# A change to a kernel

A Trainium2 kernel in raw Bass. Each change is traced through the code before it is run; then its result is given, and at the end why.

## The inputs

From the reference program:

~~~python
kernel_name = 'mk_prb_d1_jaxref_r2_836a6c'
~~~

The reference program's inputs, by name, type and shape:

~~~text
L0_attn_x: float32 [8, 1024, 512]
L0_attn_time_decay: float32 [16, 1]
L0_attn_time_first: float32 [16, 1]
L0_attn_time_mix: float32 [1, 1, 512]
L0_attn_Wk: float32 [512, 512]
L0_attn_Wv: float32 [512, 512]
L0_attn_Wr: float32 [512, 512]
L0_attn_Wo: float32 [512, 512]
L0_ffn_weight: float32 [512, 512]
L0_ffn_ln_gamma: float32 [512]
L0_ffn_ln_beta: float32 [512]
~~~

## The kernel

This version passes the check below. Parts that the changes do not touch are left out, as marked.

~~~python
from contextlib import ExitStack
import math
import concourse.bass as bass
from concourse import mybir
F32 = mybir.dt.float32
F32R = mybir.dt.float32r
ALU = mybir.AluOpType
ACT = mybir.ActivationFunctionType
AX = mybir.AxisListType
P = 128
TILE = 512
LN_EPS = 1e-5
FFN_LN_EPS = 1e-3
FFN_EPS = 1e-5
QB = 128.0
K_CLAMP = 60.0
K_EPS = 1e-16
POOL_CHUNKS, ACT_CHUNKS = (0, 1), (2, 3)
ROUND = 1.5 * 2.0 ** 23
SLOT_KINDS = ["ffn_own0", "ffn_other0", "mix_own1", "ffn_own1", "ffn_other1", "mix_next0"]
SLOTS = [(kind, ch) for kind in SLOT_KINDS for ch in range(4)]
SLOT_KINDS_B = ["ffn_other0", "ffn_own0", "mix_own1", "ffn_other1", "ffn_own1", "mix_next0"]
SLOTS_B = [(kind, ch) for kind in SLOT_KINDS_B for ch in range(4)]
STATS_ORDER = ["other0", "own1", "other1", "next0"]
FFN_AFTER = {4: "other0", 9: "own0", 16: "other1", 21: "own1"}
FFN_TILES = ["other0", "own0", "other1", "own1"]
RING = 4
BANK_USES = {"A": ["attn0", "attn1"],
             "B": ["other0", "attn0", "other1", "attn1"]}
ATTN0_AFTER = 12
def mixed_decay_kernel(nc, x, constants, weights, Wf, out):
    B, T, C = x.shape
    CH = C // P
    Q = TILE // P
    HALF = B // 2
    assert (CH, Q, T // TILE, 2 * HALF) == (4, 4, 2, B)
    CHUNKS = 2 * CH
    GROUPS = 3 * CHUNKS
    x_t = x.rearrange("b (t q p) c -> b t p q c", q=Q, p=P)
    out_t = out.rearrange("b (t q p) c -> b t p q c", q=Q, p=P)
    scratch = nc.dram_tensor("attn_scratch", (HALF, T, C), F32, kind="Internal").ap()
    scratch_t = scratch.rearrange("b (t q p) c -> b t p q c", q=Q, p=P)
    ffn_in = nc.dram_tensor("ffn_input", (B, 2, CH, P, TILE), F32, kind="Internal").ap()
    inv_row = nc.dram_tensor("mix_over_ffn", (HALF, 2, TILE), F32, kind="Internal").ap()
    with ExitStack() as ctx:
        def sb(name, shape, dt=F32, align=32):
            return ctx.enter_context(nc.sbuf_tensor(name, shape, dt, align_bytes=align))
        def sem(name):
            return ctx.enter_context(nc.semaphore(name))
        bnst = sb("bn_stats", [P, Q, 6])
        mv = sb("mean_var", [P, 2, Q, 2])
        st = sb("stat_work", [P, 6, Q])
        own = sb("own_stats", [P, 2, 4, Q])
        names = ["k", "v", "r", "o"]
        WH = {n: sb(f"w{n}_hi", [P, CH, C], F32R) for n in names}
        WL = {n: sb(f"w{n}_lo", [P, CH, C], F32R) for n in names}
        WQ = sb("w_ternary", [P, CH, C], F32R)
        X = [sb(f"x{t}", [P, Q, C]) for t in range(2)]
        XN = sb("normed", [P, Q, C])
        ZA = sb("other", [P, Q, C])
        ZB = sb("parked", [P, Q, C])
        U = sb("evacuated", [P, RING, TILE])
        WS = sb("shifted_part", [P, 2, TILE])
        XH = [sb(f"xm_hi{t}", [P, CH, TILE], F32R) for t in range(2)]
        XL = [sb(f"xm_lo{t}", [P, CH, TILE], F32R) for t in range(2)]
        AH = sb("ffn_hi", [P, CH, TILE], F32R)
        AL = sb("ffn_lo", [P, CH, TILE], F32R)
        KV = sb("k_and_kv", [P, 2, 2, TILE])
        E = sb("gate", [P, 2, TILE])
        RH = sb("rwkv_hi", [P, CH, TILE], F32R)
        RL = sb("rwkv_lo", [P, CH, TILE], F32R)
        BC = sb("mix_over_ffn_row", [P, TILE])
        S = sb("scans", [P, 2, TILE + 1])
        PLAIN = ZB
        ident = sb("ident", [P, P], F32, 64)
        cst = sb("constants", [P, 5 * CH])
        tmx, gam, bet, decay, first = (cst[:, i * CH:(i + 1) * CH] for i in range(5))
# ... lines 78 to 80 left out
        half_neg = sb("minus_half", [P, Q])
        half_pos = sb("half", [P, Q])
        inv = sb("mix_over_ffn_stat", [P, 2, Q])
        gamb = sb("gamma_beta", [P, CH])
        betb = sb("beta_beta", [P, CH])
        oth = sb("other_stats", [P, 4, Q])
        am = sb("absmax", [P, 4 * CH])
# ... lines 88 to 92 left out
        KVR = ctx.enter_context(nc.psum_tensor("kvr", [P, 3, TILE], F32))
        OUT = ctx.enter_context(nc.psum_tensor("out_banks", [P, Q, C], F32))
        TB = ctx.enter_context(nc.psum_tensor("transposed", [P, TILE], F32))
# ... lines 96 to 100 left out
        s_plain = [sem(f"plain_input_stored{ch}") for ch in range(CH)]
        s_inv = [sem(f"row_stored{t}") for t in range(2)]
        s_bc = sem("row_loaded")
        s_mix = sem("mix_input_loaded")
        s_fld = [sem(f"ffn_input_loaded{ch}") for ch in range(CH)]
        s_park = sem("parked_loaded")
        s_parkst = sem("parked_stored")
# ... lines 108 to 110 left out
        pe_t = sem("pe_slots")
# ... lines 112 to 117 left out
        act_xn = sem("act_normed")
# ... lines 119 to 124 left out
        act_u = sem("act_evacuated")
        act_h = sem("act_hi")
        act_c = sem("act_constants")
        dve_c = sem("dve_constants")
        dve_w = sem("dve_w_lo")
        dve_q = sem("dve_quantise")
        dve_min = sem("dve_k_clamped")
# ... lines 132 to 137 left out
        dve_x = sem("dve_mixed_or_clipped")
        dve_lo = sem("dve_lo")
# ... lines 140 to 145 left out
        pool_step = sem("pool_steps")
        pool_inv = sem("pool_row")
        pool_v = sem("pool_mix_input")
        dve_past = sem("dve_past_wait")
        pool_past = sem("pool_past_wait")
        pool_xn = sem("pool_normed")
        pool_za = sem("pool_other_normed")
        pool_sum = sem("pool_weight_sum")
        pool_max = sem("pool_gamma")
        STEPS, MIX_STEPS, OTHER_STEPS = 9, 3, 3
        CREDIT = 1
        BANKS = 4
        def slots_before(b, ph, n):
            return n if ph == "P" else CH + len(SLOTS) * b + n
        def ffn_stores_before(b, n):
            return 2 * b + sum(kind.startswith("ffn_own") for kind, _ in SLOTS[n % RING:n:RING])
        def mixes_before(b, n):
            return 2 * CH * (b - HALF) + sum(kind.startswith("mix") for kind, _ in SLOTS_B[:n])
        def splits_before(b, ph, n):
            if ph == "P":
                return n
            if ph == "A":
                return CH + 2 * CH * b + sum(kind.startswith("mix") for kind, _ in SLOTS[:n])
            return CH + 2 * CH * HALF + len(SLOTS) * (b - HALF) + n
        def is_split(ph, n):
            return ph != "A" or SLOTS[n][0].startswith("mix")
        def slot_of(ph, n):
            return ("mix_next0", n) if ph == "P" else (SLOTS_B if ph == "B" else SLOTS)[n]
        def first_slot(kind, ph="A"):
            return (SLOTS_B if ph == "B" else SLOTS).index((kind, 0))
        def normed_count(b, ph, kind):
            if ph == "A":
                return 4 * b + [k for k in SLOT_KINDS if "other" not in k].index(kind) + 1
            return 4 * HALF + 2 * (b - HALF) + ["mix_own1", "mix_next0"].index(kind) + 1
        def stats_number(b, ph, tile):
            if ph == "A":
                return 4 * b + STATS_ORDER.index(tile) + 1
            return 4 * HALF + 2 * (b - HALF) + ["own1", "next0"].index(tile) + 1
        def stats_place(ph, tile):
            return stats_number(0 if ph == "A" else HALF, ph, tile) % 2
        def steps_before(i, ph):
            return STEPS * i if ph == "A" else STEPS * 4 * HALF + MIX_STEPS * (i - 4 * HALF)
        def bank_use(b, ph, what):
            before = Q * BANK_USES[ph].index(what)
            if ph == "A":
                return 2 * Q * b + before
            return 2 * Q * HALF + 4 * Q * (b - HALF) + before
        def slot_ahead(g, is_last):
            return None if is_last and SLOTS[g][0] == "mix_next0" else g
        def ahead_of_part2(n):
            return n is not None and (n + 1 == len(SLOTS) or "mix" in SLOTS[n][0] or "mix" in SLOTS[n + 1][0])
        def shifted(ph, n):
            if ph == "A":
                return (WS[:, 0, :], WS[:, 1, :], BC[:, :], WS[:, 0, :])[n % CH]
            return E[:, n % 2, :] if ph == "P" and n > 1 else WS[:, n % 2, :]
        first_banks = [TB[:, :]] + [KVR[:, i, :] for i in range(3)]
        def slot_bank(ph, n):
            if ph == "P":
                return first_banks[n]
            return OUT[:, Q - 1, :] if (n % 2 == 0) == (n > ATTN0_AFTER) else TB[:, :]
        RAW = {"k": ZB[:, :, :], "v": X[1][:, :, :], "r": KV[:, :, :, :].rearrange("p a b n -> p (a b) n"),
# ... lines 207 to 209 left out
        def _(sp):
            def load_weight(n):
                i = names.index(n)
                sp.dma_start(RAW[n], weights[i].rearrange("(i p) c -> p i c", p=P)).then_inc(s_w[i], 16)
# ... lines 214 to 218 left out
            sp.dma_start(ZA[:, :, :], x_t[HALF, 0]).then_inc(s_oth, 16)
            sp.wait_ge(dve_w, CH)
            load_weight("o")
            sp.wait_ge(dve_w, 2 * CH)
            sp.dma_start(X[1][:, :, :], x_t[0, 1]).then_inc(s_x[1], 16)
            def store_ffn_input(b, n):
                kind, ch = SLOTS[n]
                bb = b + HALF if "other" in kind else b
                sp.wait_ge(act_u, slots_before(b, "A", n) + 1)
                if "other" in kind:
                    sp.dma_start(ffn_in[bb, int(kind[-1]), ch], PLAIN[:, ch, :]).then_inc(s_plain[ch], 16)
                else:
                    sp.dma_start(ffn_in[bb, int(kind[-1]), ch], U[:, n % RING, :]).then_inc(s_fst[n % RING], 16)
            def store_row(b, t):
                sp.wait_ge(pool_inv, 2 * b + t + 1)
                sp.dma_start(inv_row[b, t].rearrange("(q p) -> p q", p=P), inv[:, t, :],
                             allow_slow_non_contiguous=True).then_inc(s_inv[t], 16)
            def load_mix_input(b, t):
                sp.dma_start(XN[:, :, :], ffn_in[b, t].rearrange("c p n -> p c n")).then_inc(s_mix, 16)
                sp.dma_start(BC[:, :], inv_row[b - HALF, t].rearrange("(o n) -> o n", o=1)
                             .to_broadcast([P, TILE])).then_inc(s_bc, 16)
            def batch_a(b, is_last=False):
                for n in range(7):
                    store_ffn_input(b, n)
                sp.wait_ge(pe_t, slots_before(b, "A", first_slot("ffn_other0") + CH))
                sp.dma_start(ZA[:, :, :], x_t[b + HALF, 1]).then_inc(s_oth, 16)
                store_ffn_input(b, 7)
                store_row(b, 0)
                store_ffn_input(b, 12)
                sp.wait_ge(dve_out, BANKS + bank_use(b, "A", "attn0") + Q)
                sp.dma_start(scratch_t[b, 0], X[0][:, :, :]).then_inc(s_xst[0], 16)
                store_ffn_input(b, 13)
                sp.wait_ge(s_xst[0], 16 * b + 16)
                sp.dma_start(X[0][:, :, :], x_t[b + 1, 0]).then_inc(s_x[0], 16)
                for n in range(14, 19):
                    store_ffn_input(b, n)
                if not is_last:
                    sp.wait_ge(pe_t, slots_before(b, "A", first_slot("ffn_other1") + CH))
                    sp.dma_start(ZA[:, :, :], x_t[b + HALF + 1, 0]).then_inc(s_oth, 16)
                store_ffn_input(b, 19)
                store_row(b, 1)
                if is_last:
                    for r in range(RING):
                        sp.wait_ge(s_fst[r], 16 * 2 * HALF)
                        sp.wait_ge(s_plain[r], 16 * 2 * HALF)
                    sp.dma_start(ZB[:, :, :], Wf.rearrange("(i p) c -> p i c", p=P)).then_inc(s_w[4], 16)
                    for t in range(2):
                        sp.wait_ge(s_inv[t], 16 * HALF + 16)
                    sp.wait_ge(pe_t, slots_before(b, "A", first_slot("ffn_other1") + CH))
                    for ch in range(CH):
                        sp.dma_start(ZA[:, ch, :], ffn_in[0, 0, ch]).then_inc(s_fld[ch], 16)
                    sp.wait_ge(pe_t, slots_before(b, "A", len(SLOTS)))
                    sp.wait_ge(dve_x, splits_before(b, "A", len(SLOTS)) - 1)
                    load_mix_input(HALF, 1)
                sp.wait_ge(dve_out, BANKS + bank_use(b, "A", "attn1") + Q)
                sp.dma_start(scratch_t[b, 1], X[1][:, :, :]).then_inc(s_xst[1], 16)
                if is_last:
                    for ch in range(CH):
                        load_ffn_input(HALF, "own0", ch)
                        if ch == 0:
                            load_parked()
                sp.wait_ge(s_xst[1], 16 * b + 16)
                sp.dma_start(X[1][:, :, :], x_t[b + 1, 1]).then_inc(s_x[1], 16)
# ... lines 282 to 339 left out
        def _(pe):
# ... lines 341 to 343 left out
            def transpose_slot(b, ph, n, src):
# ... lines 345 to 349 left out
                last.then_inc(pe_t, 1)
            pe.wait_ge(pool_id, 2)
            for normed in (pool_xn, act_xn):
                pe.wait_ge(normed, CREDIT)
            for m in range(CH):
                transpose_slot(0, "P", m, XN)
            pe.wait_ge(dve_w, CH)
            pe.wait_ge(dve_x, 2)
            def slot(b, ph, n):
                kind, ch = slot_of(ph, n)
                pe.wait_ge(act_u, slots_before(b, ph, n) - (n not in (0, ATTN0_AFTER + 1)))
                if n == 1:
                    pe.wait_ge(dve_out, BANKS + bank_use(b, ph, "attn0"))
                if n == ATTN0_AFTER + 2:
                    pe.wait_ge(dve_out, BANKS + bank_use(b, ph, "attn1"))
                if n % CH == 0:
                    if "other" in kind:
                        for normed in (pool_za, act_za):
                            pe.wait_ge(normed, 2 * b + int(kind[-1]) + 1)
                    else:
                        for normed in (pool_xn, act_xn):
# ... lines 371 to 410 left out
                own_tile = what.startswith("own")
                first_bank = bank_use(b, "B", f"attn{what[-1]}" if own_tile else what)
# ... lines 413 to 427 left out
            def batch(b, ph, is_last=False, is_first=False):
                for g in range(GROUPS):
                    n = slot_ahead(g, is_last)
                    if ph == "B":
                        n = None
                    late = g == ATTN0_AFTER or (is_first and g < 2 * CH)
                    if late and n is not None:
                        project(b, ph, g)
                        slot(b, ph, n)
                    else:
                        if n is not None:
                            slot(b, ph, n)
                        project(b, ph, g)
                    if ph == "B" and g in FFN_AFTER:
                        ffn_out(b, FFN_AFTER[g])
                    if g == ATTN0_AFTER:
                        attn_out(b, ph, 0)
                attn_out(b, ph, 1)
# ... lines 446 to 452 left out
        def _(act):
            nc.scalar.preload_act_table_set("natural_log_exp_and_others")
            act.sem_inc(act_k, CREDIT)
            act.sem_inc(act_r, CREDIT)
            def evacuate(b, ph, n):
                kind, ch = slot_of(ph, n)
                bank = slot_bank(ph, n)
                m = slots_before(b, ph, n)
                mix = kind.startswith("mix")
                if ph != "B":
                    act.wait_ge(pe_t, m + 1)
                act.wait_ge(dve_lo, m + 1)
                if mix and ph != "P":
                    act.wait_ge(dve_x, splits_before(b, ph, n) - (1 if ph == "B" else 2 if n % CH else 0))
                r = n % RING
                if ph == "A":
                    act.wait_ge(s_fst[r], 16 * ffn_stores_before(b, n))
                if mix and ph == "B":
                    act.wait_ge(pool_v, mixes_before(b, n) + 1)
                    nc.scalar.activation(WS[:, n % 2, :], U[:, r, :], ACT.Copy,
                                         scale=tmx1[:, ch:ch + 1]).then_inc(act_u, 1)
                elif mix:
                    if ph != "P":
                        nc.scalar.activation(U[:, r, :], bank, ACT.Copy, scale=tmx[:, ch:ch + 1])
                    nc.scalar.activation(shifted(ph, n), bank, ACT.Copy,
                                         scale=tmx1[:, ch:ch + 1]).then_inc(act_u, 1)
                elif ph == "A":
                    if "other" in kind:
                        act.wait_ge(dve_w, 4 * CH)
                        act.wait_ge(s_plain[ch], 16 * (2 * b + int(kind[-1])))
                        nc.scalar.activation(PLAIN[:, ch, :], bank, ACT.Copy)
                    nc.scalar.activation(U[:, r, :], bank, ACT.Identity, bias=bet[:, ch:ch + 1],
                                         scale=gam[:, ch:ch + 1]).then_inc(act_u, 1)
                else:
                    act.wait_ge(s_fld[ch], 16 * (CH * (b - HALF) + FFN_TILES.index(kind[4:]) + 1))
                    if "other" in kind:
                        nc.scalar.activation(U[:, r, :], ZA[:, ch, :], ACT.Copy,
                                             scale=sc[:, 2:3]).then_inc(act_u, 1)
                    else:
                        nc.scalar.activation(U[:, r, :], ZA[:, ch, :], ACT.Identity, bias=betb[:, ch:ch + 1],
                                             scale=gamb[:, ch:ch + 1]).then_inc(act_u, 1)
            def high_part(b, ph, n):
                kind, ch = slot_of(ph, n)
                if not is_split(ph, n):
                    return
                act.wait_ge(dve_x, splits_before(b, ph, n) + 1)
                if kind.startswith("mix"):
                    t = int(kind[-1])
                    if kind == "mix_own1":
                        act.wait_ge(pe_g, CREDIT + GROUPS * b)
                    elif ph != "P":
                        act.wait_ge(pe_g, CREDIT + GROUPS * b + GROUPS // 2)
                    dst = XH[t][:, ch, :]
                else:
                    t = kind[-1]
                    if kind.startswith("ffn_own") and ch == CH - 1:
                        act.wait_ge(pe_out, bank_use(b, ph, f"other{t}") + Q)
                    else:
                        before = {"ffn_other0": 0, "ffn_own0": CH, "ffn_other1": 2 * CH - 1,
                                  "ffn_own1": 3 * CH - 1}[kind]
                        act.wait_ge(pe_ah, (4 * CH - 2) * (b - HALF) + before + ch + 1)
                    dst = AH[:, ch, :]
                nc.scalar.activation(dst, U[:, n % RING, :], ACT.Copy).then_inc(act_h, 1)
            def normalise(b, ph, kind):
                t = int(kind[-1])
                if "other" in kind:
                    tile, dst, src, stats = f"other{t}", ZA, ZA, oth
                else:
                    tile, dst, src, stats = ("own1" if t else "next0"), XN, X[t], own[:, t]
                ffn = kind.startswith("ffn")
                i = 4 * b if kind == "ffn_own0" else stats_number(b, ph, tile)
                act.wait_ge(pool_step, STEPS + steps_before(i, ph) + (OTHER_STEPS if "other" in kind else STEPS if ffn else MIX_STEPS))
                for q in ACT_CHUNKS:
                    last = nc.scalar.activation(dst[:, q, :], src[:, q, :], ACT.Identity,
                                                bias=stats[:, 2 * ffn + 1, q:q + 1],
                                                scale=stats[:, 2 * ffn, q:q + 1])
                last.then_inc(act_za if "other" in kind else act_xn, 1)
            NORMALISE_AT = {2: "ffn_other0", 6: "mix_own1", 14: "ffn_other1", 18: "mix_next0"}
            def weight_hi(n):
                act.wait_ge(s_w[names.index(n)], 16)
                for ch in range(CH):
                    nc.scalar.activation(WH[n][:, ch, :], RAW[n][:, ch, :], ACT.Copy).then_inc(hi_w[n], 1)
# ... lines 535 to 547 left out
                evacuate(0, "P", m)
            for m in range(CH):
                high_part(0, "P", m)
            act.wait_ge(pool_step, STEPS + STEPS)
            for q in ACT_CHUNKS:
                last = nc.scalar.activation(XN[:, q, :], X[0][:, q, :], ACT.Identity,
                                            bias=own[:, 0, 3, q:q + 1], scale=own[:, 0, 2, q:q + 1])
            last.then_inc(act_xn, 1)
            weight_hi("r")
            act.wait_ge(dve_w, 3 * CH)
            def exp_k(b, c):
                act.wait_ge(pe_g, CREDIT + GROUPS * b + 3 * c + 1)
                act.wait_ge(dve_rl, CHUNKS * b + c + 1)
                nc.scalar.activation(KV[:, c % 2, 0, :], KVR[:, 0, :], ACT.Exp).then_inc(act_k, 1)
            def exp_r(b, c):
                act.wait_ge(pe_g, CREDIT + GROUPS * b + 3 * c + 3)
                nc.scalar.activation(E[:, c % 2, :], KVR[:, 2, :], ACT.Exp, scale=-1.0).then_inc(act_r, 1)
                act.wait_ge(act_r, CREDIT + CHUNKS * b + c + 1)
                nc.scalar.activation(E[:, c % 2, :], E[:, c % 2, :], ACT.Ln, bias=one_c[:, :]).then_inc(act_le, 1)
# ... lines 567 to 585 left out
            def batch(b, ph, is_last=False, last_a=False):
                last = None
                for g in range(GROUPS):
                    c, m = divmod(g, 3)
                    n = slot_ahead(g, is_last)
                    part1_first = ahead_of_part2(n)
                    if part1_first:
                        evacuate(b, ph, n)
                    hurry = ph == "A" and g == GROUPS - 1
                    wait_one = ph == "A" and g == ATTN0_AFTER - 3
                    if ph == "A" and g == ATTN0_AFTER - 2:
                        high_part(b, ph, last - 1)
                    if last is not None and not hurry and not wait_one:
                        high_part(b, ph, last)
                    if n is not None and not part1_first:
                        evacuate(b, ph, n)
                    last = n
                    if ph == "A" and g in NORMALISE_AT:
                        normalise(b, ph, NORMALISE_AT[g])
                    if m == 0:
                        exp_k(b, c)
                        if c:
                            ln_sums(b, c - 1)
                            if c == CH:
                                quotient(b, c - 1)
                                rwkv_hi(b, ph, c - 1)
                    elif m == 1 and c and c != CH:
                        quotient(b, c - 1)
                    elif m == 2:
                        if c and c != CH and not hurry:
                            rwkv_hi(b, ph, c - 1)
                        if g == ATTN0_AFTER - 1:
                            high_part(b, ph, last)
                            last = None
                            if ph == "A":
                                normalise(b, ph, "ffn_own1")
                        exp_r(b, c)
                ln_sums(b, CHUNKS - 1)
                if ph == "A":
                    rwkv_hi(b, ph, CHUNKS - 2)
                elif last is not None:
                    high_part(b, ph, last)
                quotient(b, CHUNKS - 1)
                rwkv_hi(b, ph, CHUNKS - 1)
                if ph == "A":
                    for n in (len(SLOTS) - 2, len(SLOTS) - 1):
                        high_part(b, ph, n)
                if last_a:
                    act.wait_ge(dve_q, 3)
                    for i in range(CH):
                        nc.scalar.activation(WQ[:, i, :], ZB[:, i, :], ACT.Sign,
                                             bias=round_c[:, :]).then_inc(act_q, 1)
                elif ph == "A":
                    normalise(b + 1, ph, "ffn_own0")
            with act.Fori(0, HALF - 1) as b:
                batch(b, "A")
            batch(HALF - 1, "A", last_a=True)
# ... lines 643 to 647 left out
        def _(dve):
            V = nc.vector
# ... lines 650 to 678 left out
                if tile == "next0":
# ... lines 680 to 683 left out
                elif tile == "own1":
# ... lines 685 to 802 left out
            def add_out(b, ph, what, banks=None):
                use = bank_use(b, ph, what)
                t = int(what[-1])
                if what.startswith("attn"):
                    tile = X[t]
                    for normed in (pool_xn, act_xn):
                        dve.wait_ge(normed, CREDIT + (4 * HALF if ph == "B" else normed_count(b, ph, f"ffn_own{t}")))
                    if ph == "B":
                        dve.wait_ge(s_x[t], 16 * (b + t))
                else:
# ... lines 813 to 817 left out
            STATS_AT = {4: "own1", 16: "next0"}
            ADDS_AT = {5: [("other0", [0])], 6: [("other0", [1])], 7: [("other0", [2, 3])],
# ... lines 820 to 913 left out
            tile_stats(0, "A", "other0", False)
# ... lines 915 to 922 left out
        def _(pool):
            G = nc.gpsimd
            pool.sem_inc(pool_step, STEPS)
            for t in range(2):
                pool.sem_inc(s_inv[t], 16)
            G.memset(ident[:, :], 0.0).then_inc(pool_id, 1)
            pool.wait_ge(pool_id, 1)
            G.affine_select(out=ident[:, :], in_=ident[:, :], compare_op=ALU.not_equal, fill=1.0, base=0,
                            pattern=[[-1, P]], channel_multiplier=1).then_inc(pool_id, 1)
            def step(i, ph, k, instruction):
                instruction.then_inc(pool_step, 1)
                pool.wait_ge(pool_step, STEPS + steps_before(i, ph) + k)
                pool.sem_inc(pool_past, 1)
            def mix_scale(i, ph, r, dst):
                mean, var = mv[:, r, :, 0], mv[:, r, :, 1]
                pool.wait_ge(dve_mv, i + 1)
                pool.sem_inc(pool_past, 1)
                G.tensor_scalar(st[:, 5, :], mean, -1.0, 0.0, ALU.mult, ALU.add)
                step(i, ph, 1, G.tensor_scalar(st[:, 0, :], var, 1.0, LN_EPS, ALU.mult, ALU.add))
                step(i, ph, 2, G.tensor_tensor(dst[:, 0, :], st[:, 0, :], half_neg[:, :], ALU.pow))
                step(i, ph, 3, G.tensor_tensor(dst[:, 1, :], st[:, 5, :], dst[:, 0, :], ALU.mult))
            def ffn_scale(i, r, dst):
                var = mv[:, r, :, 1]
                step(i, "A", 4, G.tensor_tensor(st[:, 1, :], var, dst[:, 0, :], ALU.mult))
                step(i, "A", 5, G.tensor_tensor(st[:, 2, :], st[:, 1, :], dst[:, 0, :], ALU.mult))
                step(i, "A", 6, G.tensor_scalar(st[:, 3, :], st[:, 2, :], 1.0, FFN_LN_EPS, ALU.mult, ALU.add))
                step(i, "A", 7, G.tensor_tensor(st[:, 4, :], st[:, 3, :], half_neg[:, :], ALU.pow))
                step(i, "A", 8, G.tensor_tensor(dst[:, 2, :], st[:, 4, :], dst[:, 0, :], ALU.mult))
                step(i, "A", STEPS, G.tensor_tensor(dst[:, 3, :], st[:, 5, :], dst[:, 2, :], ALU.mult))
            def normalise(dst, src, stats, ffn, done, chunks=POOL_CHUNKS):
                pool.sem_inc(pool_past, 1)
                for q in chunks:
                    last = G.tensor_scalar(dst[:, q, :], src[:, q, :], stats[:, 2 * ffn, q:q + 1],
                                           stats[:, 2 * ffn + 1, q:q + 1], ALU.mult, ALU.add)
                last.then_inc(done, 1)
            pool.wait_ge(dve_c, 1)
            mix_scale(0, "A", 0, own[:, 0])
            normalise(XN, X[0], own[:, 0], 0, pool_xn)
            ffn_scale(0, 0, own[:, 0])
            pool.wait_ge(pe_t, CH)
            normalise(XN, X[0], own[:, 0], 1, pool_xn)
            pool.wait_ge(s_w[1], 16)
            for ch in range(CH):
                G.tensor_copy(WH["v"][:, ch, :], RAW["v"][:, ch, :]).then_inc(hi_w["v"], 1)
            pool.wait_ge(s_w[3], 16)
            for ch in range(CH):
                G.tensor_copy(WH["o"][:, ch, :], RAW["o"][:, ch, :]).then_inc(hi_w["o"], 1)
            def call(b, tile):
                return stats_number(b, "A", tile), stats_place("A", tile)
            def mix_call(b, ph, tile):
                return stats_number(b, ph, tile), ph, stats_place(ph, tile)
            def other(b, tile):
                i, r = call(b, tile)
                t = int(tile[-1])
                mean, var = mv[:, r, :, 0], mv[:, r, :, 1]
                pool.wait_ge(dve_mv, i + 1)
                pool.sem_inc(pool_past, 1)
                G.tensor_scalar(st[:, 5, :], mean, -1.0, 0.0, ALU.mult, ALU.add)
                step(i, "A", 1, G.tensor_scalar(st[:, 0, :], var, 1.0 + FFN_LN_EPS, LN_EPS * FFN_LN_EPS, ALU.mult,
                                                ALU.add))
                step(i, "A", 2, G.tensor_tensor(oth[:, 2, :], st[:, 0, :], half_neg[:, :], ALU.pow))
                step(i, "A", OTHER_STEPS, G.tensor_tensor(oth[:, 3, :], st[:, 5, :], oth[:, 2, :], ALU.mult))
                normalise(ZA, ZA, oth, 1, pool_za)
                step(i, "A", 4, G.tensor_scalar(st[:, 1, :], var, 1.0, LN_EPS, ALU.mult, ALU.add))
                step(i, "A", 5, G.tensor_tensor(st[:, 2, :], st[:, 1, :], half_neg[:, :], ALU.pow))
                step(i, "A", 6, G.tensor_tensor(st[:, 3, :], st[:, 0, :], half_pos[:, :], ALU.pow))
                pool.wait_ge(s_inv[t], 16 * b + 16)
                G.tensor_tensor(inv[:, t, :], st[:, 3, :], st[:, 2, :], ALU.mult).then_inc(pool_inv, 1)
                pool.sem_inc(pool_step, STEPS - 6)
            def batch_a(b, is_last=False):
                mix_scale(*mix_call(b, "A", "own1"), own[:, 1])
                pool.wait_ge(pe_t, slots_before(b, "A", first_slot("ffn_own0") + CH))
                normalise(XN, X[1], own[:, 1], 0, pool_xn)
                ffn_scale(*call(b, "own1"), own[:, 1])
                pool.wait_ge(pe_t, slots_before(b, "A", first_slot("mix_own1") + CH))
                normalise(XN, X[1], own[:, 1], 1, pool_xn)
                other(b, "other1")
                mix_scale(*mix_call(b, "A", "next0"), own[:, 0])
                pool.wait_ge(pe_t, slots_before(b, "A", first_slot("ffn_own1") + CH))
                normalise(XN, X[0], own[:, 0], 0, pool_xn)
                if not is_last:
                    ffn_scale(*call(b, "next0"), own[:, 0])
                    pool.wait_ge(pe_t, slots_before(b, "A", len(SLOTS)))
                    normalise(XN, X[0], own[:, 0], 1, pool_xn)
                    other(b + 1, "other0")
            def mix_input(b, n):
                kind, ch = SLOTS_B[n]
                tile = 2 * (b - HALF) + (kind == "mix_next0") + 1
                if ch == 0:
                    pool.wait_ge(s_mix, 16 * tile)
                    pool.wait_ge(s_bc, 16 * tile)
                pool.wait_ge(dve_lo, slots_before(b, "B", n) + 1)
                G.tensor_tensor(U[:, n % RING, :], XN[:, ch, :], BC[:, :], ALU.mult).then_inc(pool_v, 1)
# ... lines 1016 to 1030 left out
_X, _WEIGHTS, _FFN = "L0_attn_x", ["L0_attn_Wk", "L0_attn_Wv", "L0_attn_Wr", "L0_attn_Wo"], "L0_ffn_weight"
def kernel(**inputs):
# ... lines 1033 to 1037 left out
    C = x.shape[2]
# ... lines 1039 to 1047 left out
    args = [nc.dram_tensor(n, a.shape, mybir.dt.from_np(a.dtype), kind="ExternalInput").ap()
            for n, a in arrays.items()]
    result = nc.dram_tensor("out", x.shape, F32, kind="ExternalOutput").ap()
# ... lines 1051 to 1054 left out
~~~

## The check

Each version is built for the chip and then run in the instruction-level simulator with its race detector on. The run must end, and the outputs must be finite and agree with the reference within bounds. A version can fail by a data race, a semaphore race, a deadlock, NaN or inf, wrong values, a read of memory that it has not written, or a refusal by the build. The simulator fills memory that was never written with NaN and refuses most reads of bytes that still belong to an earlier tile. The race detector takes semaphore waits and drains, with what follows from them, as order. Queue order serves between TensorE's matmuls and transposes, except in the row-tile case below; on another engine it does not order a compute instruction's write after an earlier compute instruction's read, whatever the distance. It also counts as data races, when nothing orders them, two engines on one PSUM bank and 32-partition quadrant, reads included; two matmuls from different row tiles of one tiling mode into one bank and quadrant; and two Pool instructions in which different Q7 cores both read or both write the same 16 partitions, the cores being counted from each operand's start partition. A wait on an engine's compute instruction covers its earlier compute instructions. Most reads of SBUF or PSUM bytes last written under another tensor's name are refused, padding included.

## Change 1, to the kernel above

~~~diff
--- before.py
+++ after.py
@@ -25,6 +25,7 @@
 FFN_AFTER = {4: "other0", 9: "own0", 16: "other1", 21: "own1"}
 FFN_TILES = ["other0", "own0", "other1", "own1"]
 RING = 4
+FFN_ROOM = 176640
 BANK_USES = {"A": ["attn0", "attn1"],
              "B": ["other0", "attn0", "other1", "attn1"]}
 ATTN0_AFTER = 12
@@ -42,6 +43,7 @@
     scratch_t = scratch.rearrange("b (t q p) c -> b t p q c", q=Q, p=P)
     ffn_in = nc.dram_tensor("ffn_input", (B, 2, CH, P, TILE), F32, kind="Internal").ap()
     inv_row = nc.dram_tensor("mix_over_ffn", (HALF, 2, TILE), F32, kind="Internal").ap()
+    ratio_row = nc.dram_tensor("ffn_over_mix", (HALF, 2, TILE), F32, kind="Internal").ap()
     with ExitStack() as ctx:
         def sb(name, shape, dt=F32, align=32):
             return ctx.enter_context(nc.sbuf_tensor(name, shape, dt, align_bytes=align))
@@ -65,6 +67,8 @@
         XL = [sb(f"xm_lo{t}", [P, CH, TILE], F32R) for t in range(2)]
         AH = sb("ffn_hi", [P, CH, TILE], F32R)
         AL = sb("ffn_lo", [P, CH, TILE], F32R)
+        Y = nc.alloc_sbuf_tensor_at("own_normed", [P, CH, TILE], F32, offset=FFN_ROOM)
+        RROW = nc.alloc_sbuf_tensor_at("ffn_over_mix_rows", [P, 2, TILE], F32, offset=FFN_ROOM + 4 * CH * TILE)
         KV = sb("k_and_kv", [P, 2, 2, TILE])
         E = sb("gate", [P, 2, TILE])
         RH = sb("rwkv_hi", [P, CH, TILE], F32R)
@@ -81,6 +85,7 @@
         half_neg = sb("minus_half", [P, Q])
         half_pos = sb("half", [P, Q])
         inv = sb("mix_over_ffn_stat", [P, 2, Q])
+        ratio = sb("ffn_over_mix_stat", [P, 2, Q])
         gamb = sb("gamma_beta", [P, CH])
         betb = sb("beta_beta", [P, CH])
         oth = sb("other_stats", [P, 4, Q])
@@ -101,6 +106,8 @@
         s_plain = [sem(f"plain_input_stored{ch}") for ch in range(CH)]
         s_inv = [sem(f"row_stored{t}") for t in range(2)]
         s_bc = sem("row_loaded")
+        s_ratio = [sem(f"ratio_row_stored{t}") for t in range(2)]
+        s_rrow = [sem(f"ratio_row_loaded{t}") for t in range(2)]
         s_mix = sem("mix_input_loaded")
         s_fld = [sem(f"ffn_input_loaded{ch}") for ch in range(CH)]
         s_park = sem("parked_loaded")
@@ -125,6 +132,7 @@
         act_u = sem("act_evacuated")
         act_h = sem("act_hi")
         act_c = sem("act_constants")
+        act_first = sem("act_first_own_copied")
         dve_c = sem("dve_constants")
         dve_w = sem("dve_w_lo")
         dve_q = sem("dve_quantise")
@@ -146,17 +154,28 @@
         pool_step = sem("pool_steps")
         pool_inv = sem("pool_row")
         pool_v = sem("pool_mix_input")
+        pool_ratio = sem("pool_ratio_row")
+        pool_z = sem("pool_own_ffn_input")
         dve_past = sem("dve_past_wait")
         pool_past = sem("pool_past_wait")
         pool_xn = sem("pool_normed")
         pool_za = sem("pool_other_normed")
         pool_sum = sem("pool_weight_sum")
         pool_max = sem("pool_gamma")
-        STEPS, MIX_STEPS, OTHER_STEPS = 9, 3, 3
+        STEPS, MIX_STEPS, OTHER_STEPS = 7, 3, 3
         CREDIT = 1
         BANKS = 4
         def slots_before(b, ph, n):
             return n if ph == "P" else CH + len(SLOTS) * b + n
+        def is_virtual(n):
+            return SLOTS[n][0].startswith("ffn_own")
+        def pe_slots_before(b, ph, n):
+            if ph == "P":
+                return n
+            per_batch = sum(not is_virtual(k) for k in range(len(SLOTS)))
+            return CH + per_batch * b + sum(not is_virtual(k) for k in range(n))
+        def virtual_before(b, n):
+            return 2 * CH * b + sum(is_virtual(k) for k in range(n))
         def ffn_stores_before(b, n):
             return 2 * b + sum(kind.startswith("ffn_own") for kind, _ in SLOTS[n % RING:n:RING])
         def mixes_before(b, n):
@@ -175,8 +194,8 @@
             return (SLOTS_B if ph == "B" else SLOTS).index((kind, 0))
         def normed_count(b, ph, kind):
             if ph == "A":
-                return 4 * b + [k for k in SLOT_KINDS if "other" not in k].index(kind) + 1
-            return 4 * HALF + 2 * (b - HALF) + ["mix_own1", "mix_next0"].index(kind) + 1
+                return 2 * b + ["mix_own1", "mix_next0"].index(kind) + 1
+            return 2 * HALF
         def stats_number(b, ph, tile):
             if ph == "A":
                 return 4 * b + STATS_ORDER.index(tile) + 1
@@ -198,7 +217,7 @@
             if ph == "A":
                 return (WS[:, 0, :], WS[:, 1, :], BC[:, :], WS[:, 0, :])[n % CH]
             return E[:, n % 2, :] if ph == "P" and n > 1 else WS[:, n % 2, :]
-        first_banks = [TB[:, :]] + [KVR[:, i, :] for i in range(3)]
+        first_banks = [OUT[:, q, :] for q in range(Q)]
         def slot_bank(ph, n):
             if ph == "P":
                 return first_banks[n]
@@ -219,8 +238,14 @@
             sp.dma_start(ZA[:, :, :], x_t[HALF, 0]).then_inc(s_oth, 16)
             sp.wait_ge(dve_w, CH)
             load_weight("o")
+            sp.wait_ge(pool_ratio, 1)
+            sp.dma_start(ratio_row[0, 0].rearrange("(q p) -> p q", p=P), ratio[:, 0, :],
+                         allow_slow_non_contiguous=True).then_inc(s_ratio[0], 16)
             sp.wait_ge(dve_w, 2 * CH)
             sp.dma_start(X[1][:, :, :], x_t[0, 1]).then_inc(s_x[1], 16)
+            sp.wait_ge(s_ratio[0], 32)
+            sp.dma_start(RROW[:, 0, :], ratio_row[0, 0].rearrange("(o n) -> o n", o=1)
+                         .to_broadcast([P, TILE])).then_inc(s_rrow[0], 16)
             def store_ffn_input(b, n):
                 kind, ch = SLOTS[n]
                 bb = b + HALF if "other" in kind else b
@@ -233,6 +258,15 @@
                 sp.wait_ge(pool_inv, 2 * b + t + 1)
                 sp.dma_start(inv_row[b, t].rearrange("(q p) -> p q", p=P), inv[:, t, :],
                              allow_slow_non_contiguous=True).then_inc(s_inv[t], 16)
+            def store_ratio(b, t):
+                sp.wait_ge(pool_ratio, 2 * b + t + 1)
+                sp.dma_start(ratio_row[b, t].rearrange("(q p) -> p q", p=P), ratio[:, t, :],
+                             allow_slow_non_contiguous=True).then_inc(s_ratio[t], 16)
+            def load_ratio(b, t, reader_done):
+                sp.wait_ge(s_ratio[t], 16 * b + 32)
+                sp.wait_ge(pool_z, reader_done)
+                sp.dma_start(RROW[:, t, :], ratio_row[b, t].rearrange("(o n) -> o n", o=1)
+                             .to_broadcast([P, TILE])).then_inc(s_rrow[t], 16)
             def load_mix_input(b, t):
                 sp.dma_start(XN[:, :, :], ffn_in[b, t].rearrange("c p n -> p c n")).then_inc(s_mix, 16)
                 sp.dma_start(BC[:, :], inv_row[b - HALF, t].rearrange("(o n) -> o n", o=1)
@@ -240,23 +274,30 @@
             def batch_a(b, is_last=False):
                 for n in range(7):
                     store_ffn_input(b, n)
-                sp.wait_ge(pe_t, slots_before(b, "A", first_slot("ffn_other0") + CH))
+                sp.wait_ge(pe_t, pe_slots_before(b, "A", first_slot("ffn_other0") + CH))
                 sp.dma_start(ZA[:, :, :], x_t[b + HALF, 1]).then_inc(s_oth, 16)
                 store_ffn_input(b, 7)
                 store_row(b, 0)
+                store_ratio(b, 1)
+                load_ratio(b, 1, virtual_before(b, CH))
                 store_ffn_input(b, 12)
                 sp.wait_ge(dve_out, BANKS + bank_use(b, "A", "attn0") + Q)
                 sp.dma_start(scratch_t[b, 0], X[0][:, :, :]).then_inc(s_xst[0], 16)
                 store_ffn_input(b, 13)
                 sp.wait_ge(s_xst[0], 16 * b + 16)
                 sp.dma_start(X[0][:, :, :], x_t[b + 1, 0]).then_inc(s_x[0], 16)
-                for n in range(14, 19):
+                for n in range(14, 18):
                     store_ffn_input(b, n)
                 if not is_last:
-                    sp.wait_ge(pe_t, slots_before(b, "A", first_slot("ffn_other1") + CH))
+                    store_ratio(b + 1, 0)
+                store_ffn_input(b, 18)
+                if not is_last:
+                    sp.wait_ge(pe_t, pe_slots_before(b, "A", first_slot("ffn_other1") + CH))
                     sp.dma_start(ZA[:, :, :], x_t[b + HALF + 1, 0]).then_inc(s_oth, 16)
                 store_ffn_input(b, 19)
                 store_row(b, 1)
+                if not is_last:
+                    load_ratio(b + 1, 0, virtual_before(b, len(SLOTS)))
                 if is_last:
                     for r in range(RING):
                         sp.wait_ge(s_fst[r], 16 * 2 * HALF)
@@ -264,10 +305,10 @@
                     sp.dma_start(ZB[:, :, :], Wf.rearrange("(i p) c -> p i c", p=P)).then_inc(s_w[4], 16)
                     for t in range(2):
                         sp.wait_ge(s_inv[t], 16 * HALF + 16)
-                    sp.wait_ge(pe_t, slots_before(b, "A", first_slot("ffn_other1") + CH))
+                    sp.wait_ge(pe_t, pe_slots_before(b, "A", first_slot("ffn_other1") + CH))
                     for ch in range(CH):
                         sp.dma_start(ZA[:, ch, :], ffn_in[0, 0, ch]).then_inc(s_fld[ch], 16)
-                    sp.wait_ge(pe_t, slots_before(b, "A", len(SLOTS)))
+                    sp.wait_ge(pe_t, pe_slots_before(b, "A", len(SLOTS)))
                     sp.wait_ge(dve_x, splits_before(b, "A", len(SLOTS)) - 1)
                     load_mix_input(HALF, 1)
                 sp.wait_ge(dve_out, BANKS + bank_use(b, "A", "attn1") + Q)
@@ -354,13 +395,12 @@
             for m in range(CH):
                 transpose_slot(0, "P", m, XN)
             pe.wait_ge(dve_w, CH)
-            pe.wait_ge(dve_x, 2)
             def slot(b, ph, n):
                 kind, ch = slot_of(ph, n)
-                pe.wait_ge(act_u, slots_before(b, ph, n) - (n not in (0, ATTN0_AFTER + 1)))
-                if n == 1:
+                pe.wait_ge(act_u, slots_before(b, ph, {4: 0, 5: 0, 16: 12, 17: 12}.get(n, n - 1)))
+                if n == 5:
                     pe.wait_ge(dve_out, BANKS + bank_use(b, ph, "attn0"))
-                if n == ATTN0_AFTER + 2:
+                if n == 16:
                     pe.wait_ge(dve_out, BANKS + bank_use(b, ph, "attn1"))
                 if n % CH == 0:
                     if "other" in kind:
@@ -428,7 +468,7 @@
             def batch(b, ph, is_last=False, is_first=False):
                 for g in range(GROUPS):
                     n = slot_ahead(g, is_last)
-                    if ph == "B":
+                    if ph == "B" or n is not None and is_virtual(n):
                         n = None
                     late = g == ATTN0_AFTER or (is_first and g < 2 * CH)
                     if late and n is not None:
@@ -454,13 +494,16 @@
             nc.scalar.preload_act_table_set("natural_log_exp_and_others")
             act.sem_inc(act_k, CREDIT)
             act.sem_inc(act_r, CREDIT)
-            def evacuate(b, ph, n):
+            def evacuate(b, ph, n, copy_own=True):
                 kind, ch = slot_of(ph, n)
                 bank = slot_bank(ph, n)
                 m = slots_before(b, ph, n)
                 mix = kind.startswith("mix")
-                if ph != "B":
-                    act.wait_ge(pe_t, m + 1)
+                virtual = ph == "A" and is_virtual(n)
+                if virtual:
+                    act.wait_ge(pool_z, virtual_before(b, n) + 1)
+                elif ph != "B":
+                    act.wait_ge(pe_t, pe_slots_before(b, ph, n) + 1)
                 act.wait_ge(dve_lo, m + 1)
                 if mix and ph != "P":
                     act.wait_ge(dve_x, splits_before(b, ph, n) - (1 if ph == "B" else 2 if n % CH else 0))
@@ -473,6 +516,8 @@
                                          scale=tmx1[:, ch:ch + 1]).then_inc(act_u, 1)
                 elif mix:
                     if ph != "P":
+                        if copy_own:
+                            nc.scalar.activation(Y[:, ch, :], bank, ACT.Copy)
                         nc.scalar.activation(U[:, r, :], bank, ACT.Copy, scale=tmx[:, ch:ch + 1])
                     nc.scalar.activation(shifted(ph, n), bank, ACT.Copy,
                                          scale=tmx1[:, ch:ch + 1]).then_inc(act_u, 1)
@@ -481,7 +526,8 @@
                         act.wait_ge(dve_w, 4 * CH)
                         act.wait_ge(s_plain[ch], 16 * (2 * b + int(kind[-1])))
                         nc.scalar.activation(PLAIN[:, ch, :], bank, ACT.Copy)
-                    nc.scalar.activation(U[:, r, :], bank, ACT.Identity, bias=bet[:, ch:ch + 1],
+                    nc.scalar.activation(U[:, r, :], U[:, r, :] if virtual else bank, ACT.Identity,
+                                         bias=bet[:, ch:ch + 1],
                                          scale=gam[:, ch:ch + 1]).then_inc(act_u, 1)
                 else:
                     act.wait_ge(s_fld[ch], 16 * (CH * (b - HALF) + FFN_TILES.index(kind[4:]) + 1))
@@ -520,8 +566,8 @@
                 else:
                     tile, dst, src, stats = ("own1" if t else "next0"), XN, X[t], own[:, t]
                 ffn = kind.startswith("ffn")
-                i = 4 * b if kind == "ffn_own0" else stats_number(b, ph, tile)
-                act.wait_ge(pool_step, STEPS + steps_before(i, ph) + (OTHER_STEPS if "other" in kind else STEPS if ffn else MIX_STEPS))
+                i = stats_number(b, ph, tile)
+                act.wait_ge(pool_step, STEPS + steps_before(i, ph) + (OTHER_STEPS if "other" in kind else MIX_STEPS))
                 for q in ACT_CHUNKS:
                     last = nc.scalar.activation(dst[:, q, :], src[:, q, :], ACT.Identity,
                                                 bias=stats[:, 2 * ffn + 1, q:q + 1],
@@ -548,12 +594,10 @@
                 evacuate(0, "P", m)
             for m in range(CH):
                 high_part(0, "P", m)
-            act.wait_ge(pool_step, STEPS + STEPS)
-            for q in ACT_CHUNKS:
-                last = nc.scalar.activation(XN[:, q, :], X[0][:, q, :], ACT.Identity,
-                                            bias=own[:, 0, 3, q:q + 1], scale=own[:, 0, 2, q:q + 1])
-            last.then_inc(act_xn, 1)
             weight_hi("r")
+            for ch in range(CH):
+                last = nc.scalar.activation(Y[:, ch, :], first_banks[ch], ACT.Copy)
+            last.then_inc(act_first, 1)
             act.wait_ge(dve_w, 3 * CH)
             def exp_k(b, c):
                 act.wait_ge(pe_g, CREDIT + GROUPS * b + 3 * c + 1)
@@ -589,8 +633,9 @@
                     c, m = divmod(g, 3)
                     n = slot_ahead(g, is_last)
                     part1_first = ahead_of_part2(n)
+                    keep = not (last_a and n is not None and SLOTS[n][0] == "mix_next0")
                     if part1_first:
-                        evacuate(b, ph, n)
+                        evacuate(b, ph, n, keep)
                     hurry = ph == "A" and g == GROUPS - 1
                     wait_one = ph == "A" and g == ATTN0_AFTER - 3
                     if ph == "A" and g == ATTN0_AFTER - 2:
@@ -598,7 +643,7 @@
                     if last is not None and not hurry and not wait_one:
                         high_part(b, ph, last)
                     if n is not None and not part1_first:
-                        evacuate(b, ph, n)
+                        evacuate(b, ph, n, keep)
                     last = n
                     if ph == "A" and g in NORMALISE_AT:
                         normalise(b, ph, NORMALISE_AT[g])
@@ -617,8 +662,6 @@
                         if g == ATTN0_AFTER - 1:
                             high_part(b, ph, last)
                             last = None
-                            if ph == "A":
-                                normalise(b, ph, "ffn_own1")
                         exp_r(b, c)
                 ln_sums(b, CHUNKS - 1)
                 if ph == "A":
@@ -635,8 +678,6 @@
                     for i in range(CH):
                         nc.scalar.activation(WQ[:, i, :], ZB[:, i, :], ACT.Sign,
                                              bias=round_c[:, :]).then_inc(act_q, 1)
-                elif ph == "A":
-                    normalise(b + 1, ph, "ffn_own0")
             with act.Fori(0, HALF - 1) as b:
                 batch(b, "A")
             batch(HALF - 1, "A", last_a=True)
@@ -806,7 +847,7 @@
                 if what.startswith("attn"):
                     tile = X[t]
                     for normed in (pool_xn, act_xn):
-                        dve.wait_ge(normed, CREDIT + (4 * HALF if ph == "B" else normed_count(b, ph, f"ffn_own{t}")))
+                        dve.wait_ge(normed, CREDIT + (2 * HALF if ph == "B" else 2 * b + t))
                     if ph == "B":
                         dve.wait_ge(s_x[t], 16 * (b + t))
                 else:
@@ -925,6 +966,7 @@
             pool.sem_inc(pool_step, STEPS)
             for t in range(2):
                 pool.sem_inc(s_inv[t], 16)
+                pool.sem_inc(s_ratio[t], 16)
             G.memset(ident[:, :], 0.0).then_inc(pool_id, 1)
             pool.wait_ge(pool_id, 1)
             G.affine_select(out=ident[:, :], in_=ident[:, :], compare_op=ALU.not_equal, fill=1.0, base=0,
@@ -941,14 +983,15 @@
                 step(i, ph, 1, G.tensor_scalar(st[:, 0, :], var, 1.0, LN_EPS, ALU.mult, ALU.add))
                 step(i, ph, 2, G.tensor_tensor(dst[:, 0, :], st[:, 0, :], half_neg[:, :], ALU.pow))
                 step(i, ph, 3, G.tensor_tensor(dst[:, 1, :], st[:, 5, :], dst[:, 0, :], ALU.mult))
-            def ffn_scale(i, r, dst):
+            def ffn_scale(i, r, dst, b, t):
                 var = mv[:, r, :, 1]
                 step(i, "A", 4, G.tensor_tensor(st[:, 1, :], var, dst[:, 0, :], ALU.mult))
                 step(i, "A", 5, G.tensor_tensor(st[:, 2, :], st[:, 1, :], dst[:, 0, :], ALU.mult))
                 step(i, "A", 6, G.tensor_scalar(st[:, 3, :], st[:, 2, :], 1.0, FFN_LN_EPS, ALU.mult, ALU.add))
-                step(i, "A", 7, G.tensor_tensor(st[:, 4, :], st[:, 3, :], half_neg[:, :], ALU.pow))
-                step(i, "A", 8, G.tensor_tensor(dst[:, 2, :], st[:, 4, :], dst[:, 0, :], ALU.mult))
-                step(i, "A", STEPS, G.tensor_tensor(dst[:, 3, :], st[:, 5, :], dst[:, 2, :], ALU.mult))
+                pool.wait_ge(s_ratio[t], 16 * b + 16)
+                pool.sem_inc(pool_past, 1)
+                step(i, "A", STEPS, G.tensor_tensor(ratio[:, t, :], st[:, 3, :], half_neg[:, :], ALU.pow))
+                pool.sem_inc(pool_ratio, 1)
             def normalise(dst, src, stats, ffn, done, chunks=POOL_CHUNKS):
                 pool.sem_inc(pool_past, 1)
                 for q in chunks:
@@ -958,9 +1001,7 @@
             pool.wait_ge(dve_c, 1)
             mix_scale(0, "A", 0, own[:, 0])
             normalise(XN, X[0], own[:, 0], 0, pool_xn)
-            ffn_scale(0, 0, own[:, 0])
-            pool.wait_ge(pe_t, CH)
-            normalise(XN, X[0], own[:, 0], 1, pool_xn)
+            ffn_scale(0, 0, own[:, 0], 0, 0)
             pool.wait_ge(s_w[1], 16)
             for ch in range(CH):
                 G.tensor_copy(WH["v"][:, ch, :], RAW["v"][:, ch, :]).then_inc(hi_w["v"], 1)
@@ -990,21 +1031,34 @@
                 G.tensor_tensor(inv[:, t, :], st[:, 3, :], st[:, 2, :], ALU.mult).then_inc(pool_inv, 1)
                 pool.sem_inc(pool_step, STEPS - 6)
             def batch_a(b, is_last=False):
+                for ch in range(CH):
+                    own_ffn_input(b, first_slot("ffn_own0") + ch)
                 mix_scale(*mix_call(b, "A", "own1"), own[:, 1])
-                pool.wait_ge(pe_t, slots_before(b, "A", first_slot("ffn_own0") + CH))
+                pool.wait_ge(pe_t, pe_slots_before(b, "A", 0))
                 normalise(XN, X[1], own[:, 1], 0, pool_xn)
-                ffn_scale(*call(b, "own1"), own[:, 1])
-                pool.wait_ge(pe_t, slots_before(b, "A", first_slot("mix_own1") + CH))
-                normalise(XN, X[1], own[:, 1], 1, pool_xn)
+                ffn_scale(*call(b, "own1"), own[:, 1], b, 1)
+                for ch in range(2):
+                    own_ffn_input(b, first_slot("ffn_own1") + ch)
                 other(b, "other1")
+                for ch in range(2, CH):
+                    own_ffn_input(b, first_slot("ffn_own1") + ch)
                 mix_scale(*mix_call(b, "A", "next0"), own[:, 0])
-                pool.wait_ge(pe_t, slots_before(b, "A", first_slot("ffn_own1") + CH))
+                pool.wait_ge(pe_t, pe_slots_before(b, "A", first_slot("ffn_own1")))
                 normalise(XN, X[0], own[:, 0], 0, pool_xn)
                 if not is_last:
-                    ffn_scale(*call(b, "next0"), own[:, 0])
-                    pool.wait_ge(pe_t, slots_before(b, "A", len(SLOTS)))
-                    normalise(XN, X[0], own[:, 0], 1, pool_xn)
+                    ffn_scale(*call(b, "next0"), own[:, 0], b + 1, 0)
                     other(b + 1, "other0")
+            def own_ffn_input(b, n):
+                kind, ch = SLOTS[n]
+                t = int(kind[-1])
+                pool.wait_ge(s_rrow[t], 16 * b + 16)
+                pool.wait_ge(dve_lo, slots_before(b, "A", n) + 1)
+                if t:
+                    pool.wait_ge(act_u, slots_before(b, "A", first_slot("mix_own1") + ch) + 1)
+                else:
+                    pool.wait_ge(act_first, 1)
+                    pool.wait_ge(act_u, slots_before(b, "A", first_slot("mix_next0") + ch - len(SLOTS)) + 1)
+                G.tensor_tensor(U[:, n % RING, :], Y[:, ch, :], RROW[:, t, :], ALU.mult).then_inc(pool_z, 1)
             def mix_input(b, n):
                 kind, ch = SLOTS_B[n]
                 tile = 2 * (b - HALF) + (kind == "mix_next0") + 1
~~~

### Trace

1. The diff, in order.
 - `FFN_ROOM = 176640`; DRAM `ratio_row`; fixed-offset SBUF `Y` (8192 bytes) and `RROW` (4096 bytes); `ratio` (32 bytes).
 - New semaphores `s_ratio`, `s_rrow`, `act_first`, `pool_ratio`, `pool_z`; `STEPS` 9 to 7.
 - `pe_slots_before`, `virtual_before`; a new `normed_count`; `first_banks` moves to OUT.
 - SP: ratio row stores and loads, and `pe_t` counts.
 - PE: `dve_x` wait removed, new `act_u` table, `dve_out` waits at slots 5 and 16, virtual slots skipped.
 - ACT: `Y` copies, virtual slots in place on `U`, ffn_own normalises removed.
 - DVE: add_out threshold. Pool: shorter `ffn_scale`, `own_ffn_input`, reordered `batch_a`.

2. Where do `Y` and `RROW` lie? Bytes before AH: 96+64+96+128=384; WH and WL 65536; WQ 8192; X 16384; XN, ZA, ZB, U 32768; WS 4096; XH, XL 32768. The sum is 160128. 176640-160128=16512, which is the 16 KiB DMA scratch plus 128. If the allocator starts there, `Y` is exactly AH and `RROW` is the first half of AL. The base is not printed, but the match to the byte is strong.

3. Space: 16512+160128+16384 (AH, AL)=193024. KV 8192, E 4096, RH+RL 16384, BC 2048, S 4160 (with the gap to the 64-byte boundary of ident) and ident 512 give 228416. cst 96, two halves 64, inv 32, ratio 32, gamb and betb 64, oth 64, am 64 give 228832 against 229376. The left-out small tensors have about 500 bytes; the growth is 32. It plausibly fits.

4. Does the alias mix names? AH is written only in phase B by `high_part`; Y ends with slots 8..11 of the last A batch, because `keep` is false for mix_next0. Pool's last Y read raises `pool_z` to 8*HALF, and ACT's `evacuate` of slot 15 waits for it before any AH write. low_part is left out, but its AL values need the high part, which is later on ACT. Both stay ordered.

5. Arithmetic: the old scale was `st4*dst0` with `st4=(var*dst0²+1e-3)^-0.5`. The new one is mix-normalised Y times that `st4`, by token in the transposed layout. The row uses `(q p) -> p q` like `inv`. The values agree up to rounding.

6. Steps: `ffn_scale` gives 3+4=7. `other` gives 6 plus `STEPS - 6`=1, also 7. In A the last `next0` gives 3, and `steps_before(4*HALF+1,"B")` is 7*4*HALF+3, so it matches.

7. Ratio handshake. `pool_ratio`: prologue 1, own1 of b 2b+2, next0 2b+3; `store_ratio` waits 2b+t+1, so (b,1) is 2b+2 and (b+1,0) is 2b+3. `s_ratio`: credit 16, first store to 32; `load_ratio` waits 16b+32; the rewrite in `ffn_scale` waits 16b+16. `s_rrow` reaches 16b+16 for batch b. RROW[1] is overwritten after `pool_z` 8b+4, past the 8b of its last readers; RROW[0] after 8b+8, past 8b+4. All waits take full DMA counts. The increment of `pool_ratio` follows `step`'s own wait, so it does not outrun the pow.

8. Y write against Pool read. Slots 8..11 overwrite Y; ACT has waited `pool_z` for virtual slots 0..3. Slots 20..23 follow the waits of 12..15. Pool's reads: own1 ch waits `act_u` for slot 8+ch; own0 ch waits 4+24b-4+ch+1, the previous mix_next0; in batch 0 it is ch+1, with `act_first`. The Y copy stands before the counted activation, and a wait covers earlier ones.

9. Pool writes `U[:, n % RING, :]` with no `s_fst` wait. Can it hit a store still reading? For slot 12, the store of slot 0 was awaited by ACT before slot 4; Pool needs `dve_lo` through slot 8, later still. For slot 0 of b+1, the store of slot 12 was awaited at slot 16 (`ffn_stores_before`=2b+2), and Pool waits for slot 20's low part. The low part needs the high part, so ACT's read of U is behind it too. Ordered, given `dve_lo` as ACT's matching wait uses it.

10. PE banks. Slots up to 12: even TB, odd OUT[3]; above 12 reversed. Slot 4 (TB) follows slot 23: `act_u` 4+24b. Slot 5 (OUT[3]) follows slot 22 and attn1 of b-1: `dve_out` 4+8b. Slot 6 waits through slot 4; slot 11 through 9. Slot 16 (OUT[3]) waits through 11 and for attn0; slot 17 (TB) follows slot 10; slot 18 waits through 16, slot 23 through 21. Every reuse is covered.

11. Does the late prologue Y copy out of OUT collide? DVE may read those banks in P, but all four `high_part(0,"P",m)` wait `dve_x` m+1 before the copy. Slot 5 writes OUT[3] only after slot 4's `act_za` wait, met by an ACT normalise queued after the copy. The removed `dve_x` wait guarded TB and KVR, no longer P banks.

12. XN and X. mix_own1 counts 1+2b+1 and mix_next0 1+2b+2; add_out waits 1+2b for X[0] and 1+2b+1 for X[1], the last readers. Pool's XN writes wait `pe_t` 4+16b and 4+16b+8, past the previous transposes; ACT's at g=6 and g=18 follow `pe_t` waits at slots 6 and 18.

13. Deadlock? ACT slot 12 needs Pool ch 0, which needs RROW[1]; SP issues that load before `store_ffn_input(b, 12)`. Slots 14 and 15 need Pool to pass `other(b,"other1")`, hence the other1 statistics. DVE's place for them is left out. ZA is loaded after slot 7, and ACT needed these statistics at g=14 already, though after its slot 14. A DVE order that waits on slot 14 first would cycle; nothing printed shows that. Slot 0 of b+1 needs `other(b+1,"other0")`; the prologue's `tile_stats(0, "A", "other0", False)` suggests the loop computes it a batch ahead. SP's `store_ratio(b + 1, 0)` needs next0 at g=16 and X[0], loaded earlier.

14. Left-out `pe_t` waits with old counts would hang, but none is printed. The new Pool multiply has SBUF operands only, so it keeps Pool out of PSUM.

15. Forecast: no printed line fails. The riskiest access is Pool's write into `U`, closed by `pool.wait_ge(dve_lo, slots_before(b, "A", n) + 1)` together with ACT's earlier `s_fst` waits. The remaining doubts are the fixed offset and the left-out place of the other1 statistics. A pass is expected.

Verdict before the run: it passes the check (chance of passing: 75 in 100).

### Result

The version passed the check. It also gave the right result on a Trainium2 chip.

## Why change 1 passed

A near version failed with a data race:

~~~text
RaceCondition: Single-core race (core 0)
READ(ffn_over_mix) without proper synchronization with prior op WRITE(ffn_over_mix) that updates ratio_row_stored0 to 32, but this READ only waited on ratio_row_stored0 >= 16. Both are SDMA packets (numbered per (queue, engine) ring, over the whole run, in the order their producers registered them): prior is packets on HWDGE queue of SP (qSPDynamicHW) engines 0,1,2,3,4,5,6,7,8,9,10,11,12,13,14,15 (#10 on engine 0); current is packets on HWDGE queue of SP (qSPDynamicHW) engines 0,1,2,3,4,5,6,7,8,9,10,11,12,13,14,15 (#12 on engine 0): the two DMAs spray these bytes over their engines differently [cut]
[cut]
~~~

From that version to this one:

~~~diff
--- before.py
+++ after.py
@@ -244,5 +244,5 @@
             sp.wait_ge(dve_w, 2 * CH)
             sp.dma_start(X[1][:, :, :], x_t[0, 1]).then_inc(s_x[1], 16)
-            sp.wait_ge(s_ratio[0], 16)
+            sp.wait_ge(s_ratio[0], 32)
             sp.dma_start(RROW[:, 0, :], ratio_row[0, 0].rearrange("(o n) -> o n", o=1)
                          .to_broadcast([P, TILE])).then_inc(s_rrow[0], 16)
@@ -264,5 +264,5 @@
                              allow_slow_non_contiguous=True).then_inc(s_ratio[t], 16)
             def load_ratio(b, t, reader_done):
-                sp.wait_ge(s_ratio[t], 16 * b + 16)
+                sp.wait_ge(s_ratio[t], 16 * b + 32)
                 sp.wait_ge(pool_z, reader_done)
                 sp.dma_start(RROW[:, t, :], ratio_row[b, t].rearrange("(o n) -> o n", o=1)
~~~

The easiest place to break is the round trip of a row through DRAM. `ratio_row` is stored and read back by DMAs that the same SP queue issues. The Trainium skill's DMA page says that one queue does not order a DMA's read after an earlier DMA's write, and that a DMA which reads what an earlier one wrote must wait for that DMA's completion semaphore.

Pool pre-credits the semaphore with `pool.sem_inc(s_ratio[t], 16)`, so the first store raises `s_ratio[0]` from 16 to 32. The prologue load's `sp.wait_ge(s_ratio[0], 32)` therefore needs the store to have landed.

The near version waited for 16, which the credit alone supplies. Its message fits that prologue load: the WRITE updates `ratio_row_stored0` to 32, and the READ waited only for 16.

`load_ratio` has the same rule. For tile 1 of batch b the store ends at `16 * b + 32`, and tile 0 of batch b+1 ends at 16(b+1)+32; the near version's count was one store short in both. The message does not name those loads.

`ffn_scale` rightly waits for only `16 * b + 16`, since it must follow the previous store from `ratio`, not the coming one.

The trace in hindsight. The forecast was right. Step 7 decided it: credit 16, "first store to 32", and `load_ratio` at 16b+32 all recount correctly, although it never quotes the prologue's own wait for 32.

The recount confirms 160128, 16512 and 228832 bytes, bank uses of 4+8b, `pe_t` at 4+16b, and ring stores of 2b+2 at slot 16.

Steps 2 to 4 rested on an allocator base and small tensors that are not printed, step 9 on an inferred `dve_lo` count, and steps 13 and 14 on left-out lines. Step 4 also did not ask whether the left-out `RAW` entry uses the aliased bytes. The pass settles for this run that the kernel builds, the fixed offset is accepted, and no cycle through the other1 statistics arises.

To carry over. When a change sends data through DRAM with a store and a reload on one queue, and the semaphore starts with a credit, add the credit to the reload's wait. Count the guard on reusing the store's source separately: it is one store lower.
